# A change to a kernel

A Trainium2 kernel in Tile. Each change is traced through the code before it is run; then its result is given, and at the end why.

## The inputs

From the reference program:

~~~python
kernel_name = 'mk_seq_preln_d2_jaxref_r8_30d22e'
~~~

The reference program's inputs, by name, type and shape:

~~~text
L0_attn_x: float32 [8, 512, 128]
L0_attn_W_pe: float32 [8, 62]
L0_attn_b_pe: float32 [62]
L0_attn_stt_energy: float32 [1, 16, 1, 31]
L0_attn_W_fc: float32 [128, 128]
L0_attn_gamma: float32 [128]
L0_attn_beta: float32 [128]
L0_ffn_w_gate: float32 [352, 128]
L0_ffn_w_up: float32 [352, 128]
L0_ffn_w_down: float32 [128, 352]
L1_attn_qkv_w: float32 [128, 384]
L1_attn_qkv_b: float32 [384]
L1_attn_qn_scale: float32 [8]
L1_attn_qn_bias: float32 [8]
L1_attn_kn_scale: float32 [8]
L1_attn_kn_bias: float32 [8]
L1_attn_ttt_gate: float32 [128, 512]
L1_attn_ttt_val: float32 [128, 512]
L1_attn_ttt_proj: float32 [512, 128]
L1_attn_proj_w: float32 [128, 128]
L1_attn_proj_b: float32 [128]
L1_ffn_Wg: float32 [128, 8]
L1_ffn_bg: float32 [8]
L1_ffn_W1: float32 [8, 128, 512]
L1_ffn_b1: float32 [8, 512]
L1_ffn_W2: float32 [8, 512, 128]
L1_ffn_b2: float32 [8, 128]
~~~

## The kernel

This version passes the check below. Parts that the changes do not touch are left out, as marked.

~~~python
from contextlib import ExitStack
import concourse.bass as bass
import concourse.tile as tile
from concourse import mybir
from concourse.masks import make_identity
F32 = mybir.dt.float32
I32 = mybir.dt.int32
U32 = mybir.dt.uint32
AF = mybir.ActivationFunctionType
ALU = mybir.AluOpType
AX = mybir.AxisListType
PSUM = bass.MemoryType.PSUM
DRAM = bass.MemoryType.DRAM
P = 128
B, L, D = 8, 512, 128
T = B * L
NT = T // P
G = 4
NG = NT // G
W = G * P
H, KC = 16, 31
DH = D // H
FI = 352
BLK = 16
HID = 512
NF = HID // P
ITERS, LR = 5, 0.1
NSA, NSB, NSC = 3.4445, -4.775, 2.0315
E, CAP = 8, 1229
K = 2
PITCH = 1232
R = E * PITCH
DX = D + 2
class Ctx:
    def __init__(self, tc, ins, stack):
        self.tc, self.nc, self.ins, self.stack = tc, tc.nc, ins, stack
        nc = self.nc
        self.const = stack.enter_context(tc.tile_pool(name="const", bufs=1))
        self.x = self.const.tile([P, NT, D], F32, tag="x", name="x")
        self.ident = self.const.tile([P, P], F32, tag="ident", name="ident")
        make_identity(nc, self.ident)
        self.eps = {}
        for v in (1e-5, 1e-6):
            t = self.const.tile([P, 1], F32, tag=f"eps{v}", name="eps")
            nc.vector.memset(t, v)
            self.eps[v] = t
        self.slots = Slots(self, stack)
    def bcast(self, pool, name, n):
        t = pool.tile([P, n], F32, tag=name, name=name)
        self.nc.scalar.dma_start(out=t, in_=self.ins[name].partition_broadcast(P))
        return t
    def layernorm(self, pool, src, dst, eps, name):
# ... lines 53 to 56 left out
        rs = pool.tile([P, NT], F32, tag=f"{name}rs", name="rs")
# ... lines 58 to 60 left out
        nc.scalar.activation(sd, mv[:, :, 1], AF.Sqrt, bias=self.eps[eps])
        nc.vector.reciprocal(rs, sd)
        for i in range(NT):
            nc.vector.tensor_scalar(
                dst[:, i, :], src[:, i, :], mv[:, i, 0:1], rs[:, i : i + 1], ALU.subtract, ALU.mult
            )
def rsqrt(nc, pool, var, eps, out, n, line=lambda i: i):
    vec = nc.vector
    half = pool.tile([P, n], F32, tag=f"rsq_h{n}", name="half")
    sq = pool.tile([P, n], F32, tag=f"rsq_s{n}", name="sq")
    line(vec.tensor_scalar(out, var, eps, None, ALU.add))
    line(vec.tensor_scalar(half, out, -0.5, None, ALU.mult))
    bits = out.bitcast(I32)
    line(vec.tensor_scalar(bits, bits, 1, None, ALU.logical_shift_right))
    line(vec.tensor_scalar(bits, bits, -1.0, float(0x5F3759DF), ALU.mult, ALU.add))
    for _ in range(3):
        line(vec.tensor_tensor(sq, out, out, ALU.mult))
        line(vec.tensor_tensor(sq, sq, half, ALU.mult))
        line(vec.scalar_tensor_tensor(out, sq, 1.5, out, ALU.add, ALU.mult))
def after(tc, ins, first, sync=True):
    kind = mybir.DependencyClass.Sync if sync else mybir.DependencyClass.NoSync
    tc.add_manual_dep(
        ins.ins, first.ins.name, mybir.DependencyInfo(kind, mybir.DependencyReason.DATA), reason="order"
    )
    return ins
class Line:
    def __init__(self, tc):
        self.tc, self.last = tc, None
    def __call__(self, ins):
        if self.last is not None:
            after(self.tc, ins, self.last, sync=False)
        self.last = ins
        return ins
def grp(t, g):
    return t[:, g * G : (g + 1) * G, :]
def flat(ap):
    return ap.rearrange("p a b -> p (a b)")
def newton_rsqrt(eng, pool, var, eps, out, n, name):
    half = pool.tile([P, n], F32, tag=f"{name}_h", name="half")
    sq = pool.tile([P, n], F32, tag=f"{name}_s", name="sq")
    eng.tensor_scalar(out, var, eps, None, ALU.add)
    eng.tensor_scalar(half, out, -0.5, None, ALU.mult)
    bits = out.bitcast(I32)
    eng.tensor_scalar(bits, bits, -0.5, float(0x5F3759DF), ALU.mult, ALU.add)
    for _ in range(3):
        eng.tensor_tensor(sq, out, out, ALU.mult)
        eng.tensor_tensor(sq, sq, half, ALU.mult)
        eng.tensor_scalar(sq, sq, 1.5, None, ALU.add)
        eng.tensor_tensor(out, out, sq, ALU.mult)
def sequence_conv(cx):
    nc, tc, ins = cx.nc, cx.tc, cx.ins
    KK, NGR = 8, 4
    NJ, ND = 4, 2
    NV, NP = 6, 3
# ... lines 115 to 120 stand in the diff
        p2 = st.enter_context(tc.tile_pool(name="a_p2", bufs=2))
        dram = st.enter_context(tc.tile_pool(name="a_dram", bufs=2, space=DRAM))
        ps_e = st.enter_context(tc.tile_pool(name="a_pse", bufs=2, space=PSUM))
        ps_m = st.enter_context(tc.tile_pool(name="a_psm", bufs=1, space=PSUM))
        ps_c = st.enter_context(tc.tile_pool(name="a_psc", bufs=1, space=PSUM))
        ps_p = st.enter_context(tc.tile_pool(name="a_psp", bufs=1, space=PSUM))
# ... lines 127 to 134 stand in the diff
        nc.gpsimd.affine_select(
            out=mask_h, in_=ones, pattern=[[-DH, H]], compare_op=ALU.is_ge, fill=0.0, base=0, channel_multiplier=1
        )
        nc.gpsimd.affine_select(
# ... lines 139 to 150 stand in the diff
            nc.vector.tensor_copy(sel[:, i, i, :], mask_h)
        fold = wp.tile([P, H], F32, tag="fold", name="fold")
        nc.vector.tensor_reduce(
            fold, cx.ident.rearrange("p (j a h) -> p a h j", j=NJ, a=ND)[:, 0], AX.X, ALU.add
        )
# ... lines 156 to 163 stand in the diff
                gp(nc.gpsimd.tensor_tensor(
                    wbig[:, s, g, :, :n],
                    wrep[:, s * KC + KK * g : s * KC + KK * g + n].unsqueeze(1).to_broadcast([P, H, n]),
# ... lines 167 to 187 stand in the diff
        nc.gpsimd.tensor_copy(
            wfc_p.rearrange("p j i h -> p h i j"), wfc.rearrange("p (h i j) -> p h i j", h=H, i=ND)
        )
        wfc_t = wp.tile([P, D], F32, tag="wfc_t", name="wfc_t")
        gamma = cx.bcast(wp, "L0_attn_gamma", D)
        beta = cx.bcast(wp, "L0_attn_beta", D)
        xn = big.tile([P, NT, D], F32, tag="xn", name="xn")
        mv0 = wp.tile([P, NT, 2], F32, tag="mv0", name="mv0")
        rs0 = wp.tile([P, NT], F32, tag="rs0", name="rs0")
        off0 = wp.tile([P, NT], F32, tag="off0", name="off0")
        def stats(src, mv):
            s6 = p2.tile([P, G, 6], F32, tag="s6", name="s6")
            for j in range(G):
# ... lines 201 to 227 stand in the diff
                ))
            act(nc.scalar.copy(avg[:, PAD : PAD + L], av))
            base = p2.tile([P, DH, LB], F32, tag="base", name="base")
            far = dram.tile([P, PITCH], F32, tag="far", name="far")
            nc.sync.dma_start(out=far, in_=avg)
            for d in range(DH):
# ... lines 234 to 248 stand in the diff
        def taps(s, half_):
            s["ev"] = {g: spread(s, 0, g, "ev") for g in (2 * half_, 2 * half_ + 1)}
        def values(s, half_):
            gates(s, half_)
            taps(s, half_)
        def energy(s, g):
            if g == 0:
                s["en"] = p2.tile([P, NGR, L], F32, tag="en", name="en", bufs=3)
                s["top"] = p2.tile([P, L], F32, tag="top", name="top")
            en, top = s["en"], s["top"]
            vec(nc.vector.scalar_tensor_tensor(
                en[:, g, :], s["ev"][g], bias[:, 0, g : g + 1], s["sg"][g], ALU.add, ALU.mult
            ))
            if g == 0:
                vec(nc.vector.tensor_scalar(top, en[:, 0, :], bias[:, 2, 0:1], None, ALU.add))
            else:
                vec(nc.vector.scalar_tensor_tensor(top, en[:, g, :], bias[:, 2, g : g + 1], top, ALU.add, ALU.max))
        def turn_top(s):
            s["tt"] = tt = ps_m.tile([P, G, P], F32, tag="m", name="tt")
            for j in range(G):
                ten(nc.tensor.transpose(tt[:, j, :], s["top"][:, j * P : (j + 1) * P], cx.ident))
        def greatest(s):
            mx = p2.tile([P, G, H], F32, tag="mx", name="mx")
            vec(nc.vector.tensor_reduce(mx, s["tt"].rearrange("p j (h k) -> p j h k", h=H), AX.X, ALU.max))
            s["mw"] = mw = p2.tile([P, G, H, KK], F32, tag="wide", name="mw")
            act(nc.scalar.copy(mw, mx.unsqueeze(3).to_broadcast([P, G, H, KK])))
        def turn_greatest(s):
            s["mb"] = mb = ps_m.tile([P, G, P], F32, tag="m", name="mb")
            for j in range(G):
                ten(nc.tensor.transpose(mb[:, j, :], s["mw"][:, j].rearrange("p a b -> p (a b)"), cx.ident))
        def less(s):
            vec(nc.vector.tensor_tensor(
                s["en"], s["en"], flat(s["mb"]).unsqueeze(1).to_broadcast([P, NGR, L]), ALU.subtract
            ))
            s["w"] = []
        def weigh(s, lo, hi):
            en = s["en"]
            for g in range(lo, hi):
                if g < NP:
                    w = ps_w.tile([P, L], F32, tag=f"w{g}", name="w")
                    act(nc.scalar.activation(w, en[:, g, :], AF.Exp, bias=bias[:, 2, g : g + 1]))
                    s["w"].append(w)
                act(nc.scalar.activation(en[:, g, :], en[:, g, :], AF.Exp, bias=bias[:, 2, g : g + 1]))
        def part_sums(s):
            pn = ps_m.tile([P, L], F32, tag="m", name="pn")
            for g in range(NGR):
                ten(nc.tensor.matmul(
                    pn[32 * g : 32 * (g + 1), :], sel[:, 0].rearrange("p a h -> p (a h)"), s["en"][:, g, :],
                    start=True, stop=True,
                ))
            s["dn"] = dn = p2.tile([P, L], F32, tag="dn", name="dn")
            act(nc.scalar.copy(dn, pn))
        def sums(s):
            s["sm"] = sm = ps_m.tile([P, G, H], F32, tag="m", name="sm")
            for j in range(G):
                ten(nc.tensor.matmul(sm[:, j, :], s["dn"][:, j * P : (j + 1) * P], fold, start=True, stop=True))
        def invert(s):
            rs = p2.tile([P, G, H], F32, tag="rs", name="rs")
            vec(nc.vector.reciprocal(rs, s["sm"]))
            s["rw"] = rw = p2.tile([P, G, NJ * ND, H], F32, tag="wide", name="rw")
            act(nc.scalar.copy(rw, rs.unsqueeze(2).to_broadcast([P, G, NJ * ND, H])))
        def turn_inverse(s):
            rb = ps_m.tile([P, G, P], F32, tag="m", name="rb")
            for j in range(G):
                ten(nc.tensor.transpose(rb[:, j, :], s["rw"][:, j].rearrange("p a b -> p (a b)"), cx.ident))
            s["rbs"] = rbs = p2.tile([P, L], F32, tag="rbs", name="rbs")
            act(nc.scalar.copy(rbs, flat(rb)))
        def shared(s):
            s["pr"] = []
            for g in range(NP):
                pr = p2.tile([P, DH, L], F32, tag="pr", name="pr", bufs=3)
                for d in range(NV, DH):
                    at = slice(KK * g, KK * g + L)
                    gp(nc.gpsimd.tensor_tensor(pr[:, d, :], s["base"][:, d, at], s["en"][:, g, :], ALU.mult))
                s["pr"].append(pr)
        def product(s, g):
            if g == NP:
                s["pr"].append(p2.tile([P, DH, L], F32, tag="pr", name="pr", bufs=3))
            nv = NV if g < NP else DH
            w = s["w"][g].unsqueeze(1) if g < NP else s["en"][:, g : g + 1, :]
            at = slice(KK * g, KK * g + L)
            vec(nc.vector.tensor_tensor(
                s["pr"][g][:, :nv, :], s["base"][:, :nv, at], w.to_broadcast([P, nv, L]), ALU.mult
            ))
        def add_up(s, g):
            if g == 0:
                s["cv"] = ps_c.tile([P, L], F32, tag="c", name="cv")
            for i in range(ND):
                for j in range(NJ):
                    ten(nc.tensor.matmul(
                        s["cv"][32 * j : 32 * (j + 1), :], sel[:, i].rearrange("p a h -> p (a h)"),
                        s["pr"][g][:, i * NJ + j, :], start=(g == 0 and i == 0), stop=(g == NGR - 1 and i == ND - 1),
                    ))
        def scale_down(s):
            s["cs"] = cs = p2.tile([P, L], F32, tag="cs", name="cs")
            vec(nc.vector.tensor_tensor(cs, s["cv"], s["rbs"], ALU.mult))
        def project(s):
            s["pj"] = pj = ps_p.tile([P, G, D], F32, tag="p", name="pj")
            for j in range(G):
                ten(nc.tensor.matmul(pj[:, j, :], cx.ident, xn[:, s["b"] * G + j, :], start=True, stop=False))
                ten(nc.tensor.matmul(pj[:, j, :], s["cs"][:, j * P : (j + 1) * P], wfc_t, start=False, stop=True))
        def norm1(s, eng):
            s["mv"] = mv = p2.tile([P, G, 2], F32, tag="mv", name="mv")
            stats(s["pj"], mv)
            s["rs"], s["off"] = p2.tile([P, G], F32, tag="lrs", name="rs"), p2.tile([P, G], F32, tag="off", name="off")
            if eng is nc.vector:
                rsqrt(nc, p2, mv[:, :, 1], 1e-6, s["rs"], G)
            else:
                newton_rsqrt(eng, p2, mv[:, :, 1], 1e-6, s["rs"], G, "ln1")
            eng.tensor_tensor(s["off"], mv[:, :, 0], s["rs"], ALU.mult)
            eng.tensor_scalar(s["off"], s["off"], -1.0, None, ALU.mult)
        def finish(s, eng):
            v = p2.tile([P, G, D], F32, tag="v", name="v")
            for j in range(G):
                act(nc.scalar.activation(
                    v[:, j, :], s["pj"][:, j, :], AF.Identity, bias=s["off"][:, j : j + 1], scale=s["rs"][:, j : j + 1]
                ))
            x = grp(cx.x, s["b"])
            eng.tensor_tensor(v, v, gamma.unsqueeze(1).to_broadcast([P, G, D]), ALU.mult)
            eng.tensor_tensor(x, x, v, ALU.add)
# ... lines 369 to 407 stand in the diff
            product(cur, 0)
            if b > 1:
                finish(seq[b - 2], nc.gpsimd)
            part_sums(cur)
            sums(cur)
            if old:
# ... lines 414 to 419 stand in the diff
            invert(cur)
            if nxt:
                turn_top(nxt)
            if then:
                gates(then, 0)
            product(cur, 1)
            if nxt:
                greatest(nxt)
            turn_inverse(cur)
            if then:
                taps(then, 0)
            if nxt:
                turn_greatest(nxt)
            add_beta(b)
# ... lines 434 to 442 stand in the diff
                    energy(then, g)
                gates(then, 1)
                taps(then, 1)
            if nxt:
                less(nxt)
                weigh(nxt, 0, 1)
            if b + 3 < B:
                seq[b + 3] = means(b + 3)
            if nxt:
                weigh(nxt, 1, NGR)
            product(cur, 3)
            add_up(cur, 3)
        finish(old, nc.gpsimd)
        scale_down(cur)
        project(cur)
        norm1(cur, nc.vector)
        finish(cur, nc.vector)
        cx.slots.clear(cx, cur["spread"])
def fp4(cx, pool, src, dst, n, name):
    nc = cx.nc
    nb = n // BLK
    BIG = 2.0**22
    def work(tag, width, dt=F32):
        return pool.tile([P, width], dt, tag=f"{name}{tag}", name=tag)
    def blocks(t):
        return t.rearrange("p (b k) -> p b k", k=BLK)
    def each(t):
        return t.unsqueeze(2).to_broadcast([P, nb, BLK])
    sc = work("sc", nb)
    nc.vector.tensor_reduce(sc, blocks(src), AX.X, ALU.max, apply_absolute_value=True)
    nc.vector.tensor_scalar(sc, sc, 1.0 / 6.0, 1e-12, ALU.mult, ALU.max)
    rc = work("rc", nb)
    nc.vector.reciprocal(rc, sc)
    nc.vector.tensor_scalar(rc, rc, 1.0 - 2.0**-24, None, ALU.mult)
    nc.vector.tensor_scalar(sc, sc, -1.0, None, ALU.mult)
    v = work("v", n)
    nc.vector.tensor_tensor(blocks(v), blocks(src), each(rc), ALU.mult)
    up = work("up", n)
    nc.scalar.mul(up, v, BIG)
    nc.vector.tensor_scalar(
        up.bitcast(U32), up.bitcast(U32), 0x7F800000, 0x00400000, ALU.bitwise_and, ALU.bitwise_or
    )
    nc.vector.scalar_tensor_tensor(v, up, 1.5 * BIG, v, ALU.max, ALU.add)
    nc.vector.scalar_tensor_tensor(v, up, 1.5 * BIG, v, ALU.max, ALU.subtract)
    nc.vector.tensor_tensor(blocks(dst), blocks(v), each(sc), ALU.mult)
def fp4_ffn(cx):
    nc, tc, ins = cx.nc, cx.tc, cx.ins
    NK = 3
    part = [P, P, FI - 2 * P]
    with ExitStack() as st:
        wp = st.enter_context(tc.tile_pool(name="b_w", bufs=1))
# ... lines 494 to 501 left out
        for s, w in enumerate((ins["L0_ffn_w_gate"], ins["L0_ffn_w_up"])):
            for c in range(NK):
                at = (s * NK + c) * D
                nc.sync.dma_start(out=wraw[: part[c], at : at + D], in_=w[c * P : c * P + part[c], :])
# ... lines 506 to 509 left out
        for s in range(2):
            tp = ps_t.tile([P, NK, P], F32, tag="t", name="tp")
            for c in range(NK):
                at = (s * NK + c) * D
                nc.tensor.transpose(tp[:, c, :], wq[:, at : at + D], cx.ident)
            nc.scalar.copy(w_in[:, s, :], flat(tp)[:, :FI])
        w_out = wp.tile([P, NK, D], F32, tag="w_out", name="w_out")
        tp = ps_t.tile([P, NK, P], F32, tag="t", name="tp")
        for c in range(NK):
            at = 2 * NK * D + c * P
            nc.tensor.transpose(tp[: part[c], c, :], wq[:, at : at + part[c]], cx.ident)
        for c in range(NK):
            nc.scalar.copy(w_out[: part[c], c, :], tp[: part[c], c, :])
        xn = big.tile([P, NT, D], F32, tag="xn", name="xn")
        cx.layernorm(wp, cx.x, xn, 1e-5, "ln0")
        def hidden(g):
            xq = p2.tile([P, W], F32, tag="xq", name="xq")
            fp4(cx, p2, flat(grp(xn, g)), xq, W, "x")
            tp = ps_t.tile([P, W], F32, tag="t", name="tp")
            for j in range(G):
                nc.tensor.transpose(tp[:, j * P : (j + 1) * P], xq[:, j * P : (j + 1) * P], cx.ident)
            xt = p2.tile([P, W], F32, tag="xt", name="xt")
            nc.scalar.copy(xt, tp)
            h = p2.tile([P, G, FI], F32, tag="h", name="h")
            for j in range(G):
# ... lines 535 to 539 left out
                sg = p2.tile([P, FI], F32, tag="sg", name="sg")
                nc.scalar.activation(sg, gu[:, 0, :FI], AF.Silu)
                nc.vector.tensor_tensor(h[:, j, :], gu[:, 1, :FI], sg, ALU.mult)
            return h
        def down(g, h):
            hq = p2.tile([P, G, FI], F32, tag="hq", name="hq")
            fp4(cx, p2, flat(h), flat(hq), G * FI, "h")
            ht = p2.tile([P, NK, W], F32, tag="ht", name="ht")
            for c in range(NK):
                tp = ps_t.tile([P, W], F32, tag="t", name="tp")
                for j in range(G):
                    nc.tensor.transpose(
                        tp[: part[c], j * P : (j + 1) * P], hq[:, j, c * P : c * P + part[c]], cx.ident
                    )
                nc.scalar.copy(ht[: part[c], c, :], tp[: part[c], :])
# ... lines 555 to 561 left out
            nc.vector.tensor_tensor(grp(cx.x, g), o, grp(cx.x, g), ALU.add)
# ... lines 563 to 568 left out
def ttt(cx):
    nc, tc, ins = cx.nc, cx.tc, cx.ins
    moe = cx.moe = Moe(cx, cx.stack, cx.slots)
    STEPS = 2
    with ExitStack() as st:
# ... lines 574 to 589 left out
        b_o = cx.bcast(keep, "L1_attn_proj_b", D)
# ... lines 591 to 593 left out
        nc.vector.tensor_scalar(ident_a, cx.ident, NSA, None, ALU.mult)
        with ExitStack() as s1:
            wp = s1.enter_context(tc.tile_pool(name="c1_w", bufs=1))
# ... lines 597 to 601 left out
            b_qkv = cx.bcast(wp, "L1_attn_qkv_b", 3 * D)
            scale = wp.tile([P, 2, DH], F32, tag="scale", name="scale")
            shift = wp.tile([P, 2, DH], F32, tag="shift", name="shift")
            for i, c in enumerate("qk"):
                nc.scalar.dma_start(out=scale[:, i, :], in_=ins[f"L1_attn_{c}n_scale"].partition_broadcast(P))
                nc.scalar.dma_start(out=shift[:, i, :], in_=ins[f"L1_attn_{c}n_bias"].partition_broadcast(P))
            pp = ps.tile([P, W], F32, tag="t", name="pp")
            for c in range(NF):
                nc.tensor.transpose(pp[:, c * P : (c + 1) * P], proj[:, c, :], cx.ident)
            nc.scalar.copy(proj_t, pp)
            xn = wp.tile([P, NT, D], F32, tag="xn", name="xn")
            cx.layernorm(wp, cx.x, xn, 1e-5, "ln0")
            nrm = wp.tile([P, NT, 2 * H], F32, tag="nrm", name="nrm")
            for g in range(NG):
                tp = ps.tile([P, W], F32, tag="t", name="tp")
                for j in range(G):
                    nc.tensor.transpose(tp[:, j * P : (j + 1) * P], xn[:, g * G + j, :], cx.ident)
                xt = p2.tile([P, W], F32, tag="xt", name="xt")
                nc.scalar.copy(xt, tp)
                sq = p2.tile([P, G, 2 * D], F32, tag="sq", name="sq")
                for j in range(G):
# ... lines 623 to 625 left out
                    nc.vector.tensor_tensor(qk[:, i, :], pq[:, : 2 * D], b_qkv[:, : 2 * D], ALU.add)
                    nc.vector.tensor_tensor(v[:, i, :], pq[:, 2 * D :], b_qkv[:, 2 * D :], ALU.add)
                nc.scalar.activation(sq, grp(qk, g), AF.Square)
                nc.vector.tensor_reduce(
                    grp(nrm, g), sq.rearrange("p j (h d) -> p j h d", d=DH), AX.X, ALU.add
                )
            nc.scalar.activation(nrm, nrm, AF.Sqrt)
            nc.vector.tensor_scalar(nrm, nrm, 1e-6, None, ALU.add)
            for g in range(NG):
                nc.vector.reciprocal(grp(nrm, g), grp(nrm, g))
                r = grp(qk, g).rearrange("p j (h d) -> p (j h) d", d=DH)
                nc.vector.tensor_tensor(
                    r, r, flat(grp(nrm, g)).unsqueeze(2).to_broadcast([P, G * 2 * H, DH]), ALU.mult
                )
                for i, dst in enumerate((qt, kt)):
                    r = grp(qk, g)[:, :, i * D : (i + 1) * D].rearrange("p j (h d) -> p j h d", d=DH)
                    for c, op in ((scale, ALU.mult), (shift, ALU.add)):
                        by = c[:, i, :].unsqueeze(1).unsqueeze(1).to_broadcast([P, G, H, DH])
                        nc.gpsimd.tensor_tensor(r, r, by, op)
                    tp = ps.tile([P, W], F32, tag="t", name="tp")
                    for j in range(G):
                        nc.tensor.transpose(
                            tp[:, j * P : (j + 1) * P], qk[:, g * G + j, i * D : (i + 1) * D], cx.ident
                        )
                    nc.scalar.copy(dst[:, g * W : (g + 1) * W], tp)
            for g in range(NG):
                nc.gpsimd.tensor_tensor(grp(cx.x, g), grp(cx.x, g), b_o.unsqueeze(1).to_broadcast([P, G, D]), ALU.add)
        for step in range(STEPS):
            with ExitStack() as s2:
                gp = s2.enter_context(tc.tile_pool(name=f"c2_g{step}", bufs=1))
                grads = [gp.tile([P, HID], F32, tag=f"grad{m}", name="grad") for m in range(3)]
# ... lines 657 to 659 left out
        with ExitStack() as s4:
            wp = s4.enter_context(tc.tile_pool(name="c3_w", bufs=1))
# ... lines 662 to 668 left out
            w2 = wp.tile([P, NF, D], F32, tag="w2", name="w2")
            nc.scalar.copy(w2, pw)
            for g in range(NG):
# ... lines 672 to 687 left out
                for j in range(G):
                    for c in range(NF):
                        nc.tensor.matmul(
                            o[:, j, :], ht[:, c, j * P : (j + 1) * P], w2[:, c, :],
                            start=(c == 0), stop=(c == NF - 1),
                        )
                nc.vector.tensor_tensor(grp(cx.x, g), o, grp(cx.x, g), ALU.add)
            moe.route(NG - 1)
def newton_schulz(cx, stack, step, grads, thetas, proj, ones, ident_a):
# ... lines 697 to 699 left out
    with ExitStack() as st:
        gp = st.enter_context(tc.tile_pool(name=f"c2_w{step}", bufs=1))
# ... lines 702 to 704 left out
        ss = gp.tile([P, n3], F32, tag="ss", name="ss")
        for m in range(n3):
            sq = p2.tile([P, HID], F32, tag="sq", name="sq")
            nc.scalar.activation(sq, grads[m], AF.Square, accum_out=ss[:, m : m + 1])
        tot = ps_a.tile([P, n3], F32, tag="a", name="tot")
        nc.tensor.matmul(tot, ones, ss, start=True, stop=True)
        nrm = gp.tile([P, n3], F32, tag="nrm", name="nrm")
        nc.scalar.activation(nrm, tot, AF.Sqrt)
        nc.vector.tensor_scalar(nrm, nrm, 1e-7, None, ALU.add)
        nc.vector.reciprocal(nrm, nrm)
        nrm2 = gp.tile([P, n3], F32, tag="nrm2", name="nrm2")
        nc.vector.tensor_tensor(nrm2, nrm, nrm, ALU.mult)
        rate = gp.tile([P, n3], F32, tag="rate", name="rate")
        nc.vector.tensor_scalar(rate, nrm, -LR, None, ALU.mult)
        def transposed(m, q, mm, by=None):
# ... lines 720 to 722 left out
            if by is None:
                nc.scalar.copy(qt, pq)
# ... lines 725 to 734 left out
        for m in range(n3):
            tp = ps_b.tile([P, HID], F32, tag="b", name="tp")
            for c in range(NF):
                nc.tensor.transpose(tp[:, c * P : (c + 1) * P], grads[m][:, c * P : (c + 1) * P], cx.ident)
            gt = p2.tile([P, HID], F32, tag="gt", name="gt", bufs=3)
            if m == 1:
                nc.scalar.copy(gt, tp)
# ... lines 742 to 746 left out
        for it in range(ITERS):
            first, last = it == 0, it == ITERS - 1
            lin, aa, mm, pq, y, pa = ([None] * n3 for _ in range(6))
            for m in range(n3):
# ... lines 751 to 753 left out
                nc.vector.scalar_tensor_tensor(lin[m], aq[m][:, :P], NSB, ident_a, ALU.mult, ALU.add)
            for m in range(n3):
                mm[m] = p2.tile([P, P], F32, tag=f"m{m}", name="mm")
                nc.vector.scalar_tensor_tensor(mm[m], aa[m], NSC, lin[m], ALU.mult, ALU.add)
            if last:
                break
            nxt = [p2.tile([P, 2 * P], F32, tag=f"aq{m}", name="aq") for m in range(n3)]
            renew = it + 1 == FRESH
            for m in range(n3):
                pq[m] = ps_b.tile([P, 2 * P], F32, tag="b", name="pq")
                lo, hi = P if renew else 0, P if first else 2 * P
                nc.tensor.matmul(pq[m][:, lo:hi], mm[m], aq[m][:, lo:hi], start=True, stop=True)
                if renew:
                    nc.scalar.copy(nxt[m][:, P:], pq[m][:, P:])
# ... lines 768 to 771 left out
                else:
                    nc.scalar.copy(y[m], pq[m][:, :P])
            for m in range(n3):
# ... lines 775 to 778 left out
                if m == 1:
                    nc.scalar.copy(nxt[m][:, :P], pa[m])
                else:
                    nc.vector.tensor_copy(nxt[m][:, :P], pa[m])
            for m in range(n3):
                if renew:
                    continue
                if first:
                    nc.gpsimd.tensor_copy(nxt[m][:, P:], mm[m])
                else:
                    nc.scalar.copy(nxt[m][:, P:], pq[m][:, P:])
            prev, aq = aq, nxt
            if renew:
                for m in range(n3):
# ... lines 793 to 805 left out
                    if m == 1:
                        nc.scalar.copy(aq[m][:, :P], a)
                    else:
                        nc.vector.tensor_copy(aq[m][:, :P], a)
        for m in range(n3):
# ... lines 811 to 813 left out
            nc.vector.tensor_tensor(thetas[m], px, thetas[m], ALU.add)
            if m == 2:
# ... lines 816 to 820 left out
                nc.vector.tensor_tensor(flat(proj), pt, flat(proj), ALU.add)
def gradients(cx, stack, step, qk, v, kt, gate, val, proj, proj_t, grads):
    nc, tc = cx.nc, cx.tc
    with ExitStack() as st:
# ... lines 825 to 829 left out
        def forward(i):
# ... lines 831 to 838 left out
            nc.scalar.copy(b, pb)
# ... lines 840 to 846 left out
            nc.gpsimd.tensor_tensor(ds, ds, s, ALU.add)
# ... lines 848 to 856 left out
        for i in range(NT):
            sw, ds, h = cur
            pt = ps_s.tile([P, HID], F32, tag="pt", name="pt")
            for c in range(NF):
                nc.tensor.transpose(pt[:, c * P : (c + 1) * P], h[:, c * P : (c + 1) * P], cx.ident)
            ht = p2.tile([P, HID], F32, tag="ht", name="ht")
            nc.scalar.copy(ht, pt)
# ... lines 864 to 873 left out
            nc.tensor.transpose(pd, dp, cx.ident)
            dpt = p2.tile([P, P], F32, tag="dpt", name="dpt")
            nc.scalar.copy(dpt, pd)
# ... lines 877 to 886 left out
class Slots:
    def __init__(self, cx, stack):
        nc, tc = cx.nc, cx.tc
        dram = stack.enter_context(tc.tile_pool(name="d_dram", bufs=1, space=DRAM))
        self.rows = dram.tile([R, DX], F32, tag="rows", name="rows")
# ... lines 892 to 896 left out
        nc.gpsimd.memset(self.empty[:, :, D : D + 1].bitcast(I32), K * T)
        self.n, self.m = n // m, m
    def clear(self, cx, ins):
        nc = cx.nc
        by_p = self.rows.rearrange("(p a m) d -> p a (m d)", p=P, m=self.m)
        src = flat(self.empty).unsqueeze(1).to_broadcast([P, self.n, self.m * DX])
        after(cx.tc, nc.sync.dma_start(out=by_p, in_=src), ins)
# ... lines 904 to 906 left out
        after(cx.tc, nc.sync.dma_start(out=by_p, in_=src.unsqueeze(1).to_broadcast([P, K * T // P // 4, 4 * D])), ins)
class Moe:
    def __init__(self, cx, stack, slots):
        self.cx, self.slots, self.stack = cx, slots, stack
        nc, tc, ins = cx.nc, cx.tc, cx.ins
        self.wp = wp = stack.enter_context(tc.tile_pool(name="d_w", bufs=1))
        self.w_g = wp.tile([P, E], F32, tag="w_g", name="w_g")
        nc.sync.dma_start(out=self.w_g, in_=ins["L1_ffn_Wg"])
        self.b_g = cx.bcast(wp, "L1_ffn_bg", E)
        self.w1 = wp.tile([P, E, HID], F32, tag="w1", name="w1")
        self.w2 = wp.tile([P, E, NF, D], F32, tag="w2", name="w2")
        self.b1 = wp.tile([P, E, NF], F32, tag="b1", name="b1")
        self.b2 = wp.tile([P, E, D], F32, tag="b2", name="b2")
        for e in range(E):
            nc.sync.dma_start(out=self.w1[:, e, :], in_=ins["L1_ffn_W1"][e])
            nc.sync.dma_start(out=self.w2[:, e], in_=ins["L1_ffn_W2"][e].rearrange("(c p) d -> p c d", p=P))
            nc.scalar.dma_start(out=self.b2[:, e, :], in_=ins["L1_ffn_b2"][e].partition_broadcast(P))
# ... lines 924 to 926 left out
    def open_router(self, stack):
        cx = self.cx
# ... lines 929 to 934 left out
        nc.tensor.transpose(tp, self.b1_rows, cx.ident[: E * NF, : E * NF])
        nc.scalar.copy(self.b1.rearrange("p e c -> p (e c)"), tp)
        self.ones = cp.tile([P, P], F32, tag="ones", name="ones")
        nc.gpsimd.memset(self.ones, 1.0)
        self.before = cp.tile([P, P], F32, tag="before", name="before")
        nc.gpsimd.affine_select(
            out=self.before, in_=self.ones, pattern=[[1, P]], compare_op=ALU.is_gt, fill=0.0, base=0,
            channel_multiplier=-1,
        )
        self.rank = cp.tile([P, G, E], F32, tag="rank", name="rank")
        nc.gpsimd.iota(
            self.rank, [[0, G], [-1, E]], base=E, channel_multiplier=0, allow_small_or_imprecise_dtypes=True
        )
        self.xr = cp.tile([P, K, NT, DX], F32, tag="xr", name="xr")
        num = cp.tile([P, K, NT], I32, tag="num", name="num")
        nc.gpsimd.iota(num, [[T, K], [P, NT]], base=0, channel_multiplier=1)
        nc.gpsimd.tensor_copy(self.xr[:, :, :, D : D + 1].bitcast(I32), num.unsqueeze(3))
# ... lines 952 to 954 left out
    def route(self, g):
        cx = self.cx
        nc, tc, p2 = cx.nc, cx.tc, self.p2
        vec = nc.vector
        def small(tag, *shape, dt=F32):
            return p2.tile([P, *shape], dt, tag=tag, name=tag)
        def over_e(t):
            return t.unsqueeze(2).to_broadcast([P, G, E])
        x, at = grp(cx.x, g), slice(g * G, (g + 1) * G)
        st, mv = small("st", G, 6), small("mv", G, 2)
# ... lines 965 to 967 left out
        rs, off = small("rs", G), small("off", G)
        rsqrt(nc, p2, mv[:, :, 1], 1e-5, rs, G)
        vec.scalar_tensor_tensor(off, mv[:, :, 0], -1.0, rs, ALU.mult, ALU.mult)
        rows = [self.xr[:, k, at, :] for k in range(K)]
        for j in range(G):
            nc.scalar.activation(
                rows[0][:, j, :D], x[:, j, :], AF.Identity, bias=off[:, j : j + 1], scale=rs[:, j : j + 1]
            )
        nc.gpsimd.tensor_copy(rows[1][:, :, :D], rows[0][:, :, :D])
        tp = self.ps_t.tile([P, G, P], F32, tag="t", name="tp")
        for j in range(G):
            nc.tensor.transpose(tp[:, j, :], rows[0][:, j, :D], cx.ident)
        xt = small("xt", G, P)
# ... lines 981 to 985 left out
        lg = small("lg", G, E)
        vec.tensor_tensor(lg, pl, self.b_g.unsqueeze(1).to_broadcast([P, G, E]), ALU.add)
        hot, best, rk, tmp = small("hot", K + 1, G, E), small("best", K, G), small("rk", K, G), small("tmp", G, E)
        for k in range(K):
# ... lines 990 to 994 left out
            if k + 1 < K:
                vec.scalar_tensor_tensor(flat(lg), flat(hot[:, k]), -1e30, flat(lg), ALU.mult, ALU.add)
# ... lines 997 to 1010 left out
        nc.tensor.matmul(pos, self.before, hot, start=True, stop=False)
# ... lines 1012 to 1036 left out
    def after(self, ins, names):
        for n in names:
            self.cx.tc.add_manual_dep(
                ins.ins, n, mybir.DependencyInfo(mybir.DependencyClass.Sync, mybir.DependencyReason.DATA),
                reason="rows in DRAM",
            )
    def experts(self):
        cx = self.cx
# ... lines 1045 to 1049 left out
        with ExitStack() as st:
# ... lines 1051 to 1055 left out
            for e in range(E):
                xe = p2.tile([P, NR, DX], F32, tag="xe", name="xe")
                base = e * PITCH
                full = base + (NR - 1) * P
                rows = self.slots.rows
# ... lines 1061 to 1066 left out
                for c0 in range(0, NR, G):
# ... lines 1068 to 1084 left out
                    for i, m in zip(tiles, size):
                        at = (i - c0) * P
# ... lines 1087 to 1112 left out
            by_t = self.slots.res.rearrange("(k n p) d -> p k n d", k=K, p=P)
# ... lines 1114 to 1133 left out
        cx = Ctx(tc, ins, stack)
# ... lines 1135 to 1147 left out
    arrays, ins = {}, {}
# ... lines 1149 to 1151 left out
        ins[name] = nc.dram_tensor(f"in_{name}", a.shape, mybir.dt.from_np(a.dtype), kind="ExternalInput").ap()
# ... lines 1153 to 1157 left out
~~~

## The check

Each version is built for the chip and then run in the instruction-level simulator with its race detector on. The run must end, and the outputs must be finite and agree with the reference within bounds. A version can fail by a data race, a semaphore race, a deadlock, NaN or inf, wrong values, a read of memory that it has not written, or a refusal by the build. The simulator fills memory that was never written with NaN and refuses most reads of bytes that still belong to an earlier tile. Tile gives a tile its slot at its first write; tiles of one tag take their slots in the order in which the code first writes them, while other ready work may be reordered; a deadlock over slots is found when the kernel is built.

## Change 1, to the kernel above

~~~diff
--- before.py
+++ after.py
@@ -115,6 +115,7 @@
     PAD = KC - 1
     LB = L + KK * (NGR - 1)
     PITCH = PAD + L + 2
+    BUSY = 14
     with ExitStack() as st:
         wp = st.enter_context(tc.tile_pool(name="a_w", bufs=1))
         big = st.enter_context(tc.tile_pool(name="a_big", bufs=1))
@@ -127,8 +128,18 @@
         ps_w = st.enter_context(tc.tile_pool(name="a_psw", bufs=1, space=PSUM))
         vec, ten, act, gp = Line(tc), Line(tc), Line(tc), Line(tc)
         inv = wp.tile([P, L], F32, tag="inv", name="inv")
-        nc.gpsimd.iota(inv, [[1, L]], base=1, channel_multiplier=0, allow_small_or_imprecise_dtypes=True)
-        vec(nc.vector.reciprocal(inv, inv))
+        by_t = wp.tile([P, G], F32, tag="by_t", name="by_t")
+        nc.gpsimd.iota(by_t, [[P, G]], base=1, channel_multiplier=1, allow_small_or_imprecise_dtypes=True)
+        vec(nc.vector.reciprocal(by_t, by_t))
+        pi = ps_c.tile([P, G, P], F32, tag="c", name="pi")
+        for j in range(G):
+            ten(nc.tensor.matmul(
+                pi[:, j, :], by_t[:, j : j + 1].to_broadcast([P, P]), cx.ident, start=True, stop=True
+            ))
+        act(nc.scalar.copy(inv, flat(pi)))
+        busy = ps_p.tile([P, P], F32, tag="p", name="busy")
+        for _ in range(BUSY):
+            ten(nc.tensor.matmul(busy, cx.ident, cx.ident, start=True, stop=True))
         ones = wp.tile([P, H], F32, tag="ones", name="ones")
         nc.vector.memset(ones, 1.0)
         mask_h = wp.tile([P, H], F32, tag="mask_h", name="mask_h")
@@ -139,12 +150,6 @@
             out=mask_h, in_=mask_h, pattern=[[DH, H]], compare_op=ALU.is_ge, fill=0.0,
             base=DH - 1, channel_multiplier=-1,
         )
-        tri = wp.tile([P, G, L], F32, tag="tri", name="tri")
-        for j in range(G):
-            gp(nc.gpsimd.affine_select(
-                out=tri[:, j, :], in_=inv, pattern=[[1, L]], compare_op=ALU.is_ge, fill=0.0,
-                base=-P * j, channel_multiplier=-1,
-            ))
         sel = wp.tile([P, ND, ND, H], F32, tag="sel", name="sel")
         nc.vector.memset(sel, 0.0)
         for i in range(ND):
@@ -156,8 +161,28 @@
         wrep = wp.tile([P, 2 * KC], F32, tag="wrep", name="wrep")
         w_pe = ins["L0_attn_W_pe"]
         nc.scalar.dma_start(out=wrep, in_=bass.AP(w_pe.tensor, w_pe.offset, [[0, H], [2 * KC, DH], [1, 2 * KC]]))
+        rows = wp.tile([H, 3, NGR * KK], F32, tag="rows", name="rows")
+        nc.vector.memset(rows[:, :2, :], 0.0)
+        nc.vector.memset(rows[:, 2, :], -1e30)
+        b_pe = ins["L0_attn_b_pe"].rearrange("(s k) -> s k", s=2).partition_broadcast(H)
+        with nc.allow_non_contiguous_dma(reason="small biases, once"):
+            nc.scalar.dma_start(out=rows[:, :2, :KC], in_=b_pe)
+            nc.scalar.dma_start(out=rows[:, 2, :KC], in_=ins["L0_attn_stt_energy"].rearrange("a h b k -> (a h) (b k)"))
+        by_k = wp.tile([H, KK, 3, NGR], F32, tag="by_k", name="by_k")
+        bias = wp.tile([P, 3, NGR], F32, tag="bias", name="bias")
+        tri = wp.tile([P, G, L], F32, tag="tri", name="tri")
+        for j in range(G):
+            if j == 2:
+                gp(nc.gpsimd.tensor_copy(
+                    by_k.rearrange("h k s g -> h s g k"), rows.rearrange("h s (g k) -> h s g k", k=KK)
+                ))
+            gp(nc.gpsimd.affine_select(
+                out=tri[:, j, :], in_=inv, pattern=[[1, L]], compare_op=ALU.is_ge, fill=0.0,
+                base=-P * j, channel_multiplier=-1,
+            ))
         wbig = wp.tile([P, 2, NGR, H, KK], F32, tag="wbig", name="wbig")
         nc.gpsimd.memset(wbig, 0.0)
+        half = wp.tile([P, NGR], F32, tag="half", name="half")
         for s in (1, 0):
             for g in range(NGR):
                 n = min(KK, KC - KK * g)
@@ -167,21 +192,8 @@
                     mask_h.unsqueeze(2).to_broadcast([P, H, n]),
                     ALU.mult,
                 ))
-        rows = wp.tile([H, 3, NGR * KK], F32, tag="rows", name="rows")
-        nc.vector.memset(rows[:, :2, :], 0.0)
-        nc.vector.memset(rows[:, 2, :], -1e30)
-        b_pe = ins["L0_attn_b_pe"].rearrange("(s k) -> s k", s=2).partition_broadcast(H)
-        with nc.allow_non_contiguous_dma(reason="small biases, once"):
-            nc.scalar.dma_start(out=rows[:, :2, :KC], in_=b_pe)
-            nc.scalar.dma_start(out=rows[:, 2, :KC], in_=ins["L0_attn_stt_energy"].rearrange("a h b k -> (a h) (b k)"))
-        by_k = wp.tile([H, KK, 3, NGR], F32, tag="by_k", name="by_k")
-        nc.gpsimd.tensor_copy(by_k.rearrange("h k s g -> h s g k"), rows.rearrange("h s (g k) -> h s g k", k=KK))
-        bias = wp.tile([P, 3, NGR], F32, tag="bias", name="bias")
-        nc.scalar.dma_start(
-            out=bias.rearrange("p s g -> p (s g)"), in_=by_k.rearrange("h k s g -> h (k s g)")
-        )
-        half = wp.tile([P, NGR], F32, tag="half", name="half")
-        gp(nc.gpsimd.tensor_scalar(half, bias[:, 1, :], 0.5, None, ALU.mult))
+            if s:
+                gp(nc.gpsimd.tensor_scalar(half, bias[:, 1, :], 0.5, None, ALU.mult))
         wfc = wp.tile([P, D], F32, tag="wfc", name="wfc")
         nc.scalar.dma_start(out=wfc, in_=ins["L0_attn_W_fc"])
         wfc_p = wp.tile([P, NJ, ND, H], F32, tag="wfc_p", name="wfc_p")
@@ -201,27 +213,41 @@
                 vec(nc.vector.bn_stats(s6[:, j, :], src[:, j, :]))
             for j in range(G):
                 vec(nc.vector.bn_aggr(mv[:, j, :], s6[:, j, :]))
-        def norm0(lo, hi):
-            at = slice(lo * G, hi * G)
+        def stats0(lo, hi):
             for b in range(lo, hi):
                 stats(grp(cx.x, b), mv0[:, b * G : (b + 1) * G, :])
-            rs = rs0[:, at]
-            if lo:
-                rsqrt(nc, wp, mv0[:, at, 1], 1e-5, rs, (hi - lo) * G, vec)
-            else:
-                act(nc.scalar.activation(rs, mv0[:, at, 1], AF.Sqrt, bias=cx.eps[1e-5]))
-                vec(nc.vector.reciprocal(rs, rs))
-            vec(nc.vector.scalar_tensor_tensor(off0[:, at], mv0[:, at, 0], -1.0, rs, ALU.mult, ALU.mult))
+        def root(b):
+            at = slice(b * G, (b + 1) * G)
+            act(nc.scalar.activation(rs0[:, at], mv0[:, at, 1], AF.Sqrt, bias=cx.eps[1e-5]))
+            vec(nc.vector.reciprocal(rs0[:, at], rs0[:, at]))
+        def offset(lo, hi):
+            at = slice(lo * G, hi * G)
+            return vec(nc.vector.scalar_tensor_tensor(
+                off0[:, at], mv0[:, at, 0], -1.0, rs0[:, at], ALU.mult, ALU.mult
+            ))
+        def roots(lo, hi):
+            at, n, v = slice(lo * G, hi * G), (hi - lo) * G, nc.vector
+            out, half_, sq = rs0[:, at], wp.tile([P, n], F32, tag="rh", name="half"), wp.tile([P, n], F32, tag="rq", name="sq")
+            bits = out.bitcast(I32)
+            yield vec(v.tensor_scalar(out, mv0[:, at, 1], 1e-5, None, ALU.add))
+            yield vec(v.tensor_scalar(half_, out, -0.5, None, ALU.mult))
+            yield vec(v.tensor_scalar(bits, bits, 1, None, ALU.logical_shift_right))
+            yield vec(v.tensor_scalar(bits, bits, -1.0, float(0x5F3759DF), ALU.mult, ALU.add))
+            for _ in range(3):
+                yield vec(v.tensor_tensor(sq, out, out, ALU.mult))
+                yield vec(v.tensor_tensor(sq, sq, half_, ALU.mult))
+                yield vec(v.scalar_tensor_tensor(out, sq, 1.5, out, ALU.add, ALU.mult))
+            yield offset(lo, hi)
         def scaled(b):
             for i in range(b * G, (b + 1) * G):
                 act(nc.scalar.activation(
                     xn[:, i, :], cx.x[:, i, :], AF.Identity, bias=off0[:, i : i + 1], scale=rs0[:, i : i + 1]
                 ))
-        def means(b):
+        def means(b, pool=ps_m, tag="m"):
             avg = p2.tile([P, PITCH], F32, tag="avg", name="avg", bufs=3)
             nc.gpsimd.memset(avg[:, :PAD], 0.0)
             nc.gpsimd.memset(avg[:, PAD + L :], 0.0)
-            av = ps_m.tile([P, L], F32, tag="m", name="av")
+            av = pool.tile([P, L], F32, tag=tag, name="av")
             for j in range(G):
                 ten(nc.tensor.matmul(
                     av[:, j * P :], xn[:, b * G + j, :], tri[:, j, j * P :], start=(j == 0), stop=(j == G - 1)
@@ -234,15 +260,15 @@
                 src = bass.AP(far.tensor, far.offset + d * PITCH, [[DH * PITCH, H], [1, KK], [1, LB]])
                 last = nc.sync.dma_start(out=base[:, d, :], in_=src)
             return dict(b=b, avg=avg, base=base, spread=last)
-        def spread(s, i, g, name):
-            e = ps_e.tile([P, L], F32, tag="e", name=name)
+        def spread(s, i, g, name, place=(ps_e, "e")):
+            e = place[0].tile([P, L], F32, tag=place[1], name=name)
             now = s["avg"][:, PAD : PAD + L]
             ten(nc.tensor.matmul(e, wbig[:, i, g].rearrange("p a b -> p (a b)"), now, start=True, stop=True))
             return e
-        def gates(s, half_):
-            s["sg"] = {}
+        def gates(s, half_, places=((ps_e, "e"),) * NGR):
+            s.setdefault("sg", {})
             for g in (2 * half_, 2 * half_ + 1):
-                e = spread(s, 1, g, "eg")
+                e = spread(s, 1, g, "eg", places[g])
                 s["sg"][g] = sg = p2.tile([P, L], F32, tag="sg", name="sg", bufs=4)
                 act(nc.scalar.activation(sg, e, AF.Tanh, bias=half[:, g : g + 1], scale=0.5))
                 act(nc.scalar.activation(sg, sg, AF.Copy, bias=0.5, scale=0.5))
@@ -369,39 +395,49 @@
         def add_beta(b):
             x = grp(cx.x, b)
             nc.gpsimd.tensor_tensor(x, x, beta.unsqueeze(1).to_broadcast([P, G, D]), ALU.add)
-        norm0(0, 2)
+        stats0(0, 1)
+        root(0)
+        act(nc.scalar.dma_start(
+            out=bias.rearrange("p s g -> p (s g)"), in_=by_k.rearrange("h k s g -> h (k s g)")
+        ))
+        offset(0, 1)
+        stats0(1, 2)
         scaled(0)
+        root(1)
+        offset(1, 2)
         warm = wp.tile([P, 1], F32, tag="warm", name="warm")
         act(nc.scalar.activation(warm, cx.eps[1e-5], AF.Tanh))
         seq = {0: means(0)}
-        gates(seq[0], 0)
+        first = seq[0]
+        wide = ((ps_w, "w0"), (ps_w, "w1"), (ps_w, "w2"), (ps_c, "c"))
+        gates(first, 0, wide)
+        gates(first, 1, wide)
+        taps(first, 0)
+        stats0(2, 5)
+        for g in (0, 1):
+            energy(first, g)
+        taps(first, 1)
         scaled(1)
-        taps(seq[0], 0)
-        norm0(2, 5)
-        for g in (0, 1):
-            energy(seq[0], g)
-        values(seq[0], 1)
         wfc_ps = ps_p.tile([P, D], F32, tag="p", name="wfc_ps")
         ten(nc.tensor.transpose(wfc_ps, wfc_p.rearrange("p j i h -> p (j i h)"), cx.ident))
         act(nc.scalar.copy(wfc_t, wfc_ps))
-        seq[1] = means(1)
         for g in (2, 3):
-            energy(seq[0], g)
-        turn_top(seq[0])
-        values(seq[1], 0)
-        greatest(seq[0])
-        turn_greatest(seq[0])
-        scaled(2)
-        norm0(5, B)
-        for g in (0, 1):
-            energy(seq[1], g)
-        less(seq[0])
+            energy(first, g)
+        turn_top(first)
+        steps = roots(2, 5)
+        for _ in range(5):
+            next(steps)
+        greatest(first)
+        seq[1] = means(1, ps_p, "p")
+        for _ in steps:
+            pass
+        turn_greatest(first)
+        gates(seq[1], 0)
+        taps(seq[1], 0)
+        less(first)
+        weigh(first, 0, 1)
         gates(seq[1], 1)
-        weigh(seq[0], 0, 1)
-        seq[2] = means(2)
-        taps(seq[1], 1)
-        weigh(seq[0], 1, NGR)
-        scaled(3)
+        weigh(first, 1, NGR)
         for b in range(B):
             cur, nxt, then, old = seq[b], seq.get(b + 1), seq.get(b + 2), seq.get(b - 1)
             shared(cur)
@@ -414,6 +450,12 @@
                 scale_down(old)
                 project(old)
             add_up(cur, 0)
+            if b == 0:
+                for g in (0, 1):
+                    energy(nxt, g)
+                taps(nxt, 1)
+                scaled(2)
+                then = seq[2] = means(2, ps_p, "p")
             if nxt:
                 for g in (2, 3):
                     energy(nxt, g)
@@ -434,9 +476,15 @@
             add_up(cur, 1)
             if old:
                 norm1(old, nc.gpsimd)
+            if b == 0:
+                scaled(3)
             if b + 4 < B:
                 scaled(b + 4)
             product(cur, 2)
+            if b == 0:
+                stats0(5, B)
+                for _ in roots(5, B):
+                    pass
             add_up(cur, 2)
             if then:
                 for g in (0, 1):
~~~

### Trace

1. Hunks in order.
- Constants: `BUSY = 14`.
- `inv`: now built from `by_t` [P, 4] through matmuls into `pi` (ps_c tag "c") and a scalar copy. `busy` takes ps_p tag "p".
- `tri`: its block moves down.
- Setup: `rows`, `by_k` and `bias` tiles move up. The `by_k` copy sits inside the `tri` loop at j == 2. `half` is allocated before the `wbig` loop and computed inside it after s = 1. The old `bias` DMA is deleted there.
- Norm: `norm0` is split into `stats0`, `root`, `offset` and the generator `roots` (tags "rh", "rq").
- `means`, `spread` and `gates` take a pool and tag.
- Prologue: rewritten, now holding the `bias` DMA after `root(0)`.
- Main loop: three `if b == 0` blocks are added.

2. `inv` values. `iota(by_t, [[P, G]], base=1, channel_multiplier=1)` gives by_t[p, j] = 1 + p + 128j: 1 at (0, 0), 257 at (0, 2), 512 at (127, 3). After the reciprocal, the matmul with stationary `by_t[:, j : j + 1].to_broadcast([P, P])` computes lhsT.T @ ident (the Trainium skill's TensorE page), so pi[m, j, n] = sum over k of by_t[k, j]·I[k, n] = 1/(1 + n + 128j) on every partition m. `flat(pi)` is 1/(t+1) for t = 0..511, the old `inv`. All four outputs share a bank with `start=True`, but no matmul accumulates there, so clearing bits harms nothing. `pi` is 4·128·4 = 2048 bytes, one bank.

3. `busy`. Fourteen matmuls write [P, P] from `cx.ident`, which Ctx has filled; nothing reads the result. The next "p" tile is `wfc_ps`, written after `busy` ends. No wrong data comes from it.

4. Does `by_k` have its data? `rows` is memset on VectorE, then two DMAs land in `[:2, :KC]` and `[2, :KC]`, then at j == 2 `gpsimd.tensor_copy` reads `rows`. All writers precede the reader in the code, and the copy fills all of [16, 8, 3, 4]. `tri` for j = 0 and 1 precedes it, for j = 2 and 3 follows it; each slice reads `inv`, written earlier by the scalar copy. That part holds.

5. Who writes `bias` before its first read? Setup lines in order: `bias = wp.tile([P, 3, NGR], F32, tag="bias", name="bias")`, which writes nothing; the `tri` loop; `wbig` memset; `half = wp.tile(...)`; then `for s in (1, 0)`. First trip s = 1: four `wbig[:, 1, g]` products, g = 0..3 with n = 8, 8, 8, 7, then
`if s: gp(nc.gpsimd.tensor_scalar(half, bias[:, 1, :], 0.5, None, ALU.mult))`.
Second trip s = 0: four products, no `half`. So `bias[:, 1, :]` (4 floats on each of 128 partitions) is read there.

6. Where is the write? The deleted lines held `nc.scalar.dma_start(out=bias.rearrange(...), in_=by_k...)` just before `half`. The sole replacement is
`act(nc.scalar.dma_start(out=bias.rearrange("p s g -> p (s g)"), in_=by_k.rearrange("h k s g -> h (k s g)")))`
in the prologue, after `stats0(1..)`'s predecessor calls `stats0(0, 1)` and `root(0)`. This is straight-line Python, not inside a function called earlier. It is traced far later than the `half` instruction. The parts in between (wfc, gamma, function definitions) are printed and contain no other write to `bias`.

7. Can Tile put the DMA first? Dependencies come from the access history in traced order. At the `half` instruction the history of `bias` holds no writer, so there is no read-after-write edge. The later DMA gets a write-after-read edge from `half`, so it must follow the read. The `Line` wrappers do not help: `gp` chains gpsimd instructions only and `act` chains scalar ones. So `half` is ordered before the only write of `bias` on every schedule. `wp` has bufs=1 and the tag "bias" has just this tile, so no earlier tile of the tag supplies bytes either; the slot has not even been given by a first write.

8. Consequence: the read takes memory that nothing under that name has written. If it went ahead, `half` would be NaN (or stale bytes), and `activation(sg, e, AF.Tanh, bias=half[:, g : g + 1], scale=0.5)` would spread it through gates, energy and x. The first event is the read itself. The other users of `bias`, in `energy` and `weigh`, come after the DMA in the code and are in order.

9. PSUM count. ps_e 2, ps_m 1, ps_c 1, ps_p 1, ps_w w0..w2 3: eight banks, as many as exist. The new uses share tags: `gates(first, ...)` puts its four [P, 512] tiles in w0, w1, w2 and "c", each read by Tanh before `weigh` or `add_up` writes those tags again. "c" held `pi`, whose copy precedes. `means(1, ps_p, "p")` comes after `wfc_ps` is copied out; `means(2, ps_p, "p")` at b = 0 comes before any `project`, which first occurs at b = 1.

10. `roots(2, 5)`: n = 12, slice 8:20. The generator has 4 + 9 + 1 = 14 yields; five are taken by `next(steps)`, the rest by `for _ in steps`. `offset` runs last. `roots(5, B)`: n = 12 again, slice 20:32, same tag shape. `scaled(2)` and `scaled(3)` run after roots(2, 5); `scaled(4)` at b = 0 covers i = 16..19, inside 8:20. `scaled(5)` at b = 1 follows `roots(5, B)`. Closed.

11. Main loop at b = 0: `nxt = seq[1]`, with gates 0 and 1 and taps 0 done in the prologue; the new block performs energy 0 and 1 and `taps(nxt, 1)` before the existing energy 2 and 3, so `s["ev"]` holds keys 2 and 3 by then. `then` starts as None and becomes `seq[2]` in the block, before `gates(then, 0)`. `s.setdefault("sg", {})` keeps both halves. `sg` with bufs=4 rotates: `first`'s four are consumed by its energies before `seq[1]` gates are written. Sound.

12. Weighing. The value rebuild, the PSUM sharing and the generator all stand. The fault is the `half` read of `bias` placed ahead of the only DMA that fills it, certain on every schedule because the dependency runs the wrong way. Later NaN would follow from it, but the unwritten read is met first; a builder that instead stalls over the unplaced slot is a lesser possibility. Forecast: the version should fail by reading memory never written.

Verdict before the run: it reads memory that it has not written, or goes out of bounds (chance of passing: 4 in 100).

### Result

The version read memory that it had not written, or went out of bounds.

~~~text
RuntimeError: Attempt to read data for sbuf tensor bias_153 (id: 20) accessed memory that's uninitialized
~~~

## Trying a fix

Steps 5 to 7 already found this fault. The tensor `bias_153` (id: 20) in the message is the tile `bias`, whose slice `bias[:, 1, :]` feeds `half` before its only DMA is traced. The write must precede the `wbig` loop; moving it there keeps the early `half` between the two halves of that loop.

~~~diff
--- before.py
+++ after.py
@@ -181,4 +181,7 @@
                 base=-P * j, channel_multiplier=-1,
             ))
+        nc.scalar.dma_start(
+            out=bias.rearrange("p s g -> p (s g)"), in_=by_k.rearrange("h k s g -> h (k s g)")
+        )
         wbig = wp.tile([P, 2, NGR, H, KK], F32, tag="wbig", name="wbig")
         nc.gpsimd.memset(wbig, 0.0)
@@ -398,7 +401,4 @@
         stats0(0, 1)
         root(0)
-        act(nc.scalar.dma_start(
-            out=bias.rearrange("p s g -> p (s g)"), in_=by_k.rearrange("h k s g -> h (k s g)")
-        ))
         offset(0, 1)
         stats0(1, 2)
~~~

The DMA now follows the `by_k` copy and precedes `half`, so the read waits for its data. It needs only `by_k`, behind two `tri` slices and `inv`, so no cycle forms; outside `act` it stays free relative to `root(0)`. Tiles and space are unchanged. The remaining risk is `gates(seq[1], 1)`, which needs slots of tag "e" freed by later energies: `product(cur, 0)` and those energies do not wait for it, so it should resolve. Chance of passing: 88 in 100.

The patched version passed the check.

The pass confirms that tracing the DMA before the read cures the fault, and that the reuse of tag "e" does not deadlock. The patched version was not run on a chip. It gives up the DMA's place in the `act` line after `root(0)`; the early `half` stays. "The write must precede the `wbig` loop" is too strict: it must only be traced after the `by_k` copy, whose output it reads, and before the `half` line.

## Why change 1 failed

The deciding rule is that a read gets a wait only for writes already traced. It comes from Tile's dependency tracking, and the passing patch agrees with it. Before the change, the DMA stood directly before `half`, and that order protected the read. A chip would be harmed too (not run): `half` would be computed from leftover SBUF bytes, and it is the bias of every gate's `Tanh`.

The trace in hindsight. Steps 5 to 7 decided it. The recounts hold: 14 yields in `roots`, slices 8:20 and 20:32, eight PSUM banks, `pi` equal to 1/(t+1).

Step 7's remark on the slot follows from the slot rule stated in the check, and the result does not test it. The stall that step 12 kept as a lesser possibility did not occur: the build finished and the read itself was refused. The PSUM sharing and the generator of steps 9 and 10 and the loop blocks of step 11 are supported by the patched version, which keeps them and passes. Step 9 did not take up tag "e", where `gates(seq[1], 1)` is traced before the energies that free its slots; the pass shows no deadlock there. No second fault appeared.

To carry over. When a change moves the DMA that fills a tile later in the code, check each reader of that tile that stayed, or was moved, ahead of it: Tile orders a read only after writes already traced, so chaining each engine's own instructions cannot restore the order.
